# Two graph layers: masked eight-head attention, then three-hop attention-weighted diffusion

A Trainium2 kernel in raw Bass, and a series of changes to it. Each change is traced through the code, then its result is given.

The kernel walks over the graphs of a batch and, in each `step`, runs layer 0 of one graph beside layer 1 of the graph before it; `FIRST`, `FULL` and `LAST` are the plans for the start, the loop and the end. Every engine has its own instruction stream, and the four compute engines go through the same `SLOTS`, in which the 32 attention units (eight heads by four row tiles) and the other jobs are placed. A unit's scores pass from TensorE to a maximum on VectorE, an exponential on ScalarE, a scaling on GpSimd, a transpose on TensorE and a split into high and low parts for the next product. `probs` rotates over three buffers, `score_bank` and `turned_bank` over two PSUM banks each, and the jobs over a ring of three banks. All order between engines comes from counted semaphores; those that count per graph are wrapped in `Signal`, and their totals rise by a fixed number per graph.

## The inputs

The reference program's inputs, by name, type and shape:

~~~text
x: float32 [16, 512, 256]
adj: float32 [16, 512, 512]
nodemask: bool [16, 512]
L0_gnn_W_qkv: float32 [256, 1536]
L0_gnn_W_out: float32 [512, 256]
L0_gnn_b_out: float32 [256]
L1_gnn_Wv: float32 [256, 256]
L1_gnn_bv: float32 [256]
L1_gnn_aw: float32 [512, 1]
L1_gnn_ab: float32 [1]
L1_gnn_Wk: float32 [3, 256, 256]
L1_gnn_bk: float32 [3, 256]
~~~

## The kernel

This version passes the check below. Parts that the changes do not touch are left out, as marked.

~~~python
from contextlib import ExitStack
import concourse.bass as bass
from concourse import mybir
P = 128
F32 = mybir.dt.float32
F32R = mybir.dt.float32r
BF16 = mybir.dt.bfloat16
U8 = mybir.dt.uint8
ALU = mybir.AluOpType
ACT = mybir.ActivationFunctionType
HEADS = 8
DH = 64
GAIN = 0.33
SCORE_SCALE = DH ** -0.5
SLOPE = 0.2
EPS_NORM = 1e-5
EPS_SUM = 1e-12
MASKED = 1e30
LOWEST = -3.0e38
LAYER0_JOBS = [
    (-1, "x_transpose", 0), (-1, "x_transpose", 1), (-1, "query", 0), (-1, "key", 0),
    (0, "value", 0), (1, "value", 1), (2, "value", 2), (3, "value", 3),
# ... lines 23 to 34 left out
               (30, "head_split", 0), (30, "head_split", 1), (33, "head_split", 2), (35, "head_split", 3)]
LAYER1_SIDE = [(0, "moments0", 0), (1, "normalize0", 0),
               (9, "edge_score", 0), (9, "edge_score", 1), (10, "alpha_exp", 0), (10, "alpha_exp", 1),
               (11, "alpha_split", 0), (11, "alpha_split", 1), (11, "edge_score", 2), (11, "edge_score", 3),
               (12, "alpha_exp", 2), (12, "alpha_exp", 3), (13, "alpha_split", 2), (13, "alpha_split", 3),
               (21, "hop1_split", 0), (21, "hop1_split", 1), (27, "moments1", 0), (28, "normalize1", 0)]
SPLITS = ("x_transpose", "query", "key", "value", "mixed_value", "x1_transpose", "hop12",
          "edge_split", "head_split", "alpha_split", "hop1_split")
RING = 3
SLOTS = range(-1, 36)
class Plan:
    def __init__(self, layer0, layer1, offset):
        jobs = (LAYER0_JOBS if layer0 else []) + (LAYER1_JOBS if layer1 else [])
        side = (LAYER0_SIDE if layer0 else []) + (LAYER1_SIDE if layer1 else [])
        self.jobs = sorted(jobs, key=lambda j: j[0])
        self.layer0, self.layer1 = layer0, layer1
        self.slots = {slot: [j[1:] for j in self.jobs if j[0] == slot] for slot in SLOTS}
        self.side = {slot: [j[1:] for j in side if j[0] == slot] for slot in SLOTS}
        self.order = {j[1:]: n for n, j in enumerate(self.jobs)}
        self.bank = {j[1:]: (n + offset) % RING for n, j in enumerate(self.jobs)}
        split = [j for slot in SLOTS for j in self.side[slot] + self.slots[slot] if j[0] in SPLITS]
        self.split = {j: n for n, j in enumerate(split)}
FULL = Plan(True, True, 0)
FIRST = Plan(True, False, (-len(LAYER0_JOBS)) % RING)
LAST = Plan(False, True, 0)
assert len(FULL.jobs) % RING == 0
class Signal:
    def __init__(self, sem, first, full):
        self.sem, self.first, self.full = sem, first, full
    def total(self, step, count, unit=1):
        if isinstance(step, int):
            return ((0 if step == 0 else self.first + (step - 1) * self.full) + count) * unit
        assert self.first + count > 0, "a wait on a register must be on a value above zero"
        return step * (self.full * unit) + (self.first - self.full + count) * unit
    def wait(self, eng, step, count, unit=1):
        value = self.total(step, count, unit)
        if not isinstance(value, int) or value > 0:
            eng.wait_ge(self.sem, value)
def graph_layers(nc, x, adj, nodemask, w_qkv, w_out, b_out, w_v, b_v, att_w, att_b, w_k, b_k, out):
    B, N, D = x.shape
    NT = N // P
    KT = D // P
    HD = HEADS * DH
    HT = HD // P
    PAIRS = HEADS // 2
    UNITS = HEADS * NT
    HOPS = w_k.shape[0]
    BUFS = 3
    assert NT == 4 and KT == 2 and HT == 4 and HOPS == 3 and N == 512
    ctx = ExitStack()
    with ctx:
        def sb(name, shape, dt=F32):
            return ctx.enter_context(nc.sbuf_tensor(name, shape, dt))
        def sem(name):
            return ctx.enter_context(nc.semaphore(name))
        def every(name, count):
            return Signal(sem(name), count, count)
        def layer1_only(name, count):
            return Signal(sem(name), 0, count)
# ... lines 94 to 119 left out
        hop1 = sb("hop1", [P, NT, D])
        hop_hi, hop_lo = sb("hop_hi", [P, NT, D + 2], F32R), sb("hop_lo", [P, NT, D + 2], F32R)
        target_score = sb("target_score", [P, NT])
        alpha_inv = sb("alpha_inv", [P, NT])
        alpha_sum = sb("alpha_sum", [P, NT])
        stats0, stats1 = sb("stats0", [P, NT, 6]), sb("stats1", [P, NT, 6])
        mean0, mean1 = sb("mean0", [P, NT, 2]), sb("mean1", [P, NT, 2])
        var0, var1 = sb("var0", [P, NT]), sb("var1", [P, NT])
        rstd0, rstd1 = sb("rstd0", [P, NT]), sb("rstd1", [P, NT])
        wait_carrier = sb("wait_carrier", [P, 1])
        ident = sb("ident", [P, P])
        neg_half = sb("neg_half", [P, NT])
        mask_col = sb("mask_col", [P, B * NT])
        wqkv_hi = sb("wqkv_hi", [P, KT, 3, HD], F32R)
        wqkv_lo = sb("wqkv_lo", [P, KT, 3, HD], F32R)
        wout_hi, wout_lo = sb("wout_hi", [P, HT, D], F32R), sb("wout_lo", [P, HT, D], F32R)
        wmix_hi, wmix_lo = sb("wmix_hi", [P, KT, D], F32R), sb("wmix_lo", [P, KT, D], F32R)
        w12_hi, w12_lo = sb("w12_hi", [P, KT, 2 * D], F32R), sb("w12_lo", [P, KT, 2 * D], F32R)
        w0_hi, w0_lo = sb("w0_hi", [P, KT, D + 2], F32R), sb("w0_lo", [P, KT, D + 2], F32R)
        wsrc_hi, wsrc_lo = sb("wsrc_hi", [P, KT, P], F32R), sb("wsrc_lo", [P, KT, P], F32R)
        b_out_all = sb("b_out_all", [P, D])
        bk_sum = sb("bk_sum", [P, D])
        score_const = sb("score_const", [P, 1])
        def flat(t):
            return t[:, :, :].rearrange("p a b -> p (a b)")
        wqkv_raw = [flat(adj_t)[:, 0:3 * HD], flat(adj_in)[:, 0:3 * HD]]
        wk_raw = flat(heads)[:, 0:KT * HOPS * D].rearrange("p (t k d) -> p t k d", t=KT, k=HOPS)
        ones = flat(heads)[:, KT * HOPS * D:KT * HOPS * D + P]
        ones_pairs = ones[:, 0:2 * NT].rearrange("p (t o) -> p t o", t=NT)
        wout = mix
        wv_raw = hop1[:, 0:KT, :]
        wv1_t = hop1[:, KT:2 * KT, :]
        wvh = flat(x1).rearrange("p (t n) -> p t n", t=KT)
        wvh_t = y
        wmix_raw = edge[:, 0, :].rearrange("p (t d) -> p t d", t=KT)
        bv_rep = edge[:, 1, 0:KT * P].rearrange("p (t m) -> p t m", t=KT)
        src_rep = edge[:, 1, KT * P:2 * KT * P].rearrange("p (t m) -> p t m", t=KT)
        bk_raw = flat(probs)[:, 0:HOPS * D].rearrange("p (k d) -> p k d", k=HOPS)
        small = probs[:, 2, :]
        att_cols = small[:, 0:4].rearrange("p (g o) -> p g o", o=1)
        bv_cols = small[:, 4:6].rearrange("p (g o) -> p g o", o=1)
# ... lines 161 to 166 left out
        bank = [ctx.enter_context(nc.psum_tensor(f"job_bank{i}", [P, 512], F32)) for i in range(RING)]
        score_bank = [ctx.enter_context(nc.psum_tensor(f"score_bank{i}", [P, 512], F32)) for i in range(2)]
        turned_bank = [ctx.enter_context(nc.psum_tensor(f"turned_bank{i}", [P, 512], F32)) for i in range(2)]
        out_bank = ctx.enter_context(nc.psum_tensor("out_bank", [P, 512], F32))
# ... lines 171 to 204 left out
        x_bias_written = every("x_bias_written", 1)
        job_done = Signal(sem("job_done"), len(FIRST.jobs), len(FULL.jobs))
        high_written = Signal(sem("high_written"), len(FIRST.split), len(FULL.split))
        split_written = Signal(sem("split_written"), len(FIRST.split), len(FULL.split))
        scores_done = every("scores_done", UNITS)
        max_written = every("max_written", UNITS)
        exp_bias_written = every("exp_bias_written", UNITS)
        exp_written = every("exp_written", UNITS)
        inv_written = every("inv_written", UNITS)
        probs_written = every("probs_written", UNITS)
        probs_turned = every("probs_turned", UNITS)
        turned_high = every("turned_high", UNITS)
        turned_split = every("turned_split", UNITS)
        head_done = every("head_done", HEADS)
        head_low_copied = every("head_low_copied", HEADS)
        head_written = every("head_written", HEADS)
        edge_exp_written = every("edge_exp_written", NT)
        edge_written = every("edge_written", NT)
        adj_part_written = every("adj_part_written", NT)
        mix_written = every("mix_written", 2)
        moments0 = layer1_only("moments0", 2 * NT + 1)
        rstd0_written = layer1_only("rstd0_written", 1)
        x1_written = layer1_only("x1_written", NT)
# ... lines 228 to 253 left out
        def f32(t):
            return t.bitcast(F32)
        def halves(b):
            return b[:, :].rearrange("p (a d) -> p a d", a=2)
# ... lines 258 to 279 left out
            def loaded_once():
                sp.wait_ge(wqkv_loaded, 16 * KT)
# ... lines 282 to 303 left out
            def store_graph(s, g):
                loaded_once()
                out_written.wait(sp, s, 1)
                sp.dma_start(out[bass.ds(g, 1)].rearrange("b (t p) d -> p (b t) d", p=P), y[:, :, :]
                             ).then_inc(out_stored.sem, 16)
# ... lines 309 to 318 left out
        def _(pe):
            def split_product(dst, pairs, first=True):
                for n, (a_hi, a_lo, b_hi, b_lo) in enumerate(pairs):
                    nc.tensor.matmul(dst, a_hi, b_hi, start=(n == 0), stop=False)
                    nc.tensor.matmul(dst, a_hi, b_lo, start=False, stop=False)
                    last = nc.tensor.matmul(dst, a_lo, b_hi, start=False, stop=(n == len(pairs) - 1))
                return last
            pe.wait_ge(ident_written, 1)
            pe.wait_ge(setup_dve, MASK_ROWS_STEP)
            nc.tensor.transpose(bank[0][:, 0:B * NT], mask_rows, ident[0:B * NT, 0:B * NT]).then_inc(setup_pe, 1)
            pe.wait_ge(setup_act, 2)
            for t in range(HT):
                for c in range(KT):
# ... lines 332 to 334 left out
            last.then_inc(setup_pe, 1)
            pe.wait_ge(wv_loaded, 16)
            for t in range(KT):
                for c in range(KT):
                    last = nc.tensor.transpose(score_bank[0][:, t * D + c * P:t * D + (c + 1) * P],
                                               wv_raw[:, c, t * P:(t + 1) * P], ident[:, :])
            last.then_inc(setup_pe, 1)
            pe.wait_ge(setup_dve, PROJ_READY_STEP)
            for c in range(KT):
                for t in range(HT):
# ... lines 345 to 354 left out
            last.then_inc(setup_pe, 1)
            pe.wait_ge(setup_dve, SETUP_DVE_STEPS)
            def bank_read(plan, name, index):
                if name in SPLITS:
                    return split_written, plan.split[name, index] + 1
                return {"adj_transpose": edge_exp_written, "adj_product": adj_part_written,
                        "out_product": mix_written, "hop0": hop0_written, "source_score": edge_score_written,
                        "diffuse2": hop1_written, "diffuse1": hops_summed
                        }[name], NT if name == "source_score" else index + 1
            def begin(plan, s, name, index):
                n = plan.order[name, index] - RING
                if n >= 0:
                    signal, count = bank_read(plan, *plan.jobs[n][1:])
                    signal.wait(pe, s, count)
                elif not isinstance(s, int) or s > 0:
                    signal, count = bank_read(FULL, *LAYER0_JOBS[n][1:])
                    signal.wait(pe, s - 1, count)
                return bank[plan.bank[name, index]]
            def split_ready(plan, s, name, index):
                split_written.wait(pe, s, plan.split[name, index] + 1)
            def tile(index):
                return slice(index * P, (index + 1) * P)
            def job(plan, s, name, index):
                done = job_done.sem
                b = begin(plan, s, name, index)
                if name in ("x_transpose", "x1_transpose", "adj_transpose"):
                    if index == 0:
                        if name == "x_transpose":
                            x_loaded.wait(pe, s, 1, 16)
                        elif name == "adj_transpose":
                            adj_loaded.wait(pe, s, 1, 16)
                        else:
                            x1_written.wait(pe, s, NT)
                    src = {"x_transpose": x_in, "x1_transpose": x1, "adj_transpose": adj_in}[name]
                    for t in range(NT):
# ... lines 390 to 442 left out
            def score(s, plan, u):
                h, i = divmod(u, NT)
                pair, rows = h // 2, slice((h % 2) * DH, (h % 2 + 1) * DH)
                if i == 0 and h % 2 == 0:
                    split_ready(plan, s, "key", pair)
                max_written.wait(pe, s, u - 1)
                split_product(score_bank[u % 2][:, :],
                              [(q_hi[rows, pair % 2, tile(i)], q_lo[rows, pair % 2, tile(i)],
                                k_hi[rows, pair % 2, :], k_lo[rows, pair % 2, :])]).then_inc(scores_done.sem, 1)
            def turn(s, u):
                probs_written.wait(pe, s, u + 1)
                turned_split.wait(pe, s, u - 1)
                for j in range(NT):
                    last = nc.tensor.transpose(turned_bank[u % 2][:, tile(j)], probs[:, u % BUFS, tile(j)], ident[:, :])
                last.then_inc(probs_turned.sem, 1)
            def weigh(s, plan, h):
                if h == 0:
                    split_ready(plan, s, "value", NT - 1)
                head_written.wait(pe, s, h)
                turned_split.wait(pe, s, NT * h + NT)
                for j in range(NT):
                    both = value[:, j, h, :, :].rearrange("p a d -> p (a d)")
                    nc.tensor.matmul(out_bank[:, :], both, turned_hi[:, j, :], start=(j == 0), stop=False)
                    last = nc.tensor.matmul(out_bank[:, :], both, turned_lo[:, j, :], start=False, stop=(j == NT - 1))
                last.then_inc(head_done.sem, 1)
            def step(s, plan):
                for slot in SLOTS:
                    if plan.layer0 and 0 <= slot < UNITS:
                        score(s, plan, slot)
                    for name, index in plan.slots[slot]:
                        job(plan, s, name, index)
                    if plan.layer0 and slot % NT == 2 and 0 <= slot // NT - 1 < HEADS:
                        weigh(s, plan, slot // NT - 1)
                    if plan.layer0 and 0 <= slot - 2 < UNITS:
                        turn(s, slot - 2)
            step(0, FIRST)
            with pe.Fori(1, B) as s:
                step(s, FULL)
            step(B, LAST)
        @block.scalar
        def _(act):
            for t in range(KT):
                act.wait_ge(wqkv_loaded, 16 * KT)
                cols = wqkv_raw[t].rearrange("p (h i d) -> p i h d", h=HEADS, i=3)
                nc.scalar.activation(wvh[:, t, :].rearrange("p (h d) -> p h d", h=HEADS), cols[:, 2], ACT.Copy
                                     ).then_inc(setup_act, 1)
            for t in range(KT):
                cols = wqkv_raw[t].rearrange("p (h i d) -> p i h d", h=HEADS, i=3)
                for i in range(3):
                    nc.scalar.activation(wqkv_hi[:, t, i, :].rearrange("p (h d) -> p h d", h=HEADS), cols[:, i],
                                         ACT.Copy).then_inc(setup_hi, 1)
            act.wait_ge(wk_loaded, 16 * KT)
            for t in range(KT):
                nc.scalar.activation(w12_hi[:, t, :].rearrange("p (k d) -> p k d", k=2), wk_raw[:, t, 1:3, :],
                                     ACT.Copy).then_inc(setup_hi, 1)
            for t in range(KT):
                act.wait_ge(setup_dve, ATT_PROJ_STEP)
                nc.scalar.activation(w0_hi[:, t, 0:D], wk_raw[:, t, 0, :], ACT.Copy).then_inc(setup_hi, 1)
                nc.scalar.activation(w0_hi[:, t, D:D + 2], att_proj[:, t, :], ACT.Copy).then_inc(setup_hi, 1)
                nc.scalar.activation(wsrc_hi[:, t, :], src_rep[:, t, :], ACT.Copy).then_inc(setup_hi, 1)
                nc.scalar.activation(wmix_hi[:, t, :], wmix_raw[:, t, :], ACT.Copy).then_inc(setup_hi, 1)
            for t in range(HT):
                nc.scalar.activation(wout_hi[:, t, :], wout[:, t, :], ACT.Copy).then_inc(setup_hi, 1)
            act.wait_ge(setup_dve, SETUP_DVE_STEPS)
            def split(plan, s, name, index):
                if name in plan_banks:
                    job_done.wait(act, s, plan.order[name, index] + 1)
                elif name == "edge_split":
                    edge_written.wait(act, s, index + 1)
                    if index == 0 and plan.layer1:
                        job_done.wait(act, s, plan.order["diffuse1", NT - 1] + 1)
                elif name == "alpha_split":
                    alpha_written.wait(act, s, index + 1)
                elif name == "hop1_split":
                    hop1_written.wait(act, s, 2 * index + 2)
                    job_done.wait(act, s, plan.order["diffuse2", NT - 1] + 1)
                elif name == "head_split":
                    head_written.wait(act, s, 2 * index + 2)
                    scores_done.wait(act, s, UNITS - 2 * NT if index < 2 else UNITS)
                if name == "mixed_value":
                    b = bank[plan.bank[name, index]]
# ... lines 524 to 534 left out
            def job(plan, s, name, index):
                if name in SPLITS:
                    split(plan, s, name, index)
                elif name == "adj_transpose":
                    b = bank[plan.bank[name, index]]
                    job_done.wait(act, s, plan.order[name, index] + 1)
                    nc.scalar.activation(adj_t[:, index, :], b[:, :], ACT.Copy)
                    if index >= 2:
                        split_written.wait(act, s, plan.split["edge_split", index - 2] + 1)
                    nc.scalar.activation(edge[:, index % 2, :], b[:, :], ACT.Exp, scale=-1.0
                                         ).then_inc(edge_exp_written.sem, 1)
                elif name == "edge_score":
                    job_done.wait(act, s, plan.order["source_score", 0] + 1)
                    hop0_written.wait(act, s, NT)
                    if index >= 2:
                        split_written.wait(act, s, plan.split["alpha_split", index - 2] + 1)
                    nc.scalar.activation(edge[:, index % 2, :], bank[plan.bank["source_score", 0]][:, :], ACT.Identity,
                                         bias=target_score[:, index:index + 1]).then_inc(edge_score_written.sem, 1)
                elif name == "alpha_exp":
                    leaky_written.wait(act, s, index + 1)
                    nc.scalar.activation(edge[:, index % 2, :], edge[:, index % 2, :], ACT.Exp
                                         ).then_inc(alpha_exp_written.sem, 1)
            def exponent(s, u):
                i, half = u % NT, probs[:, u % BUFS, :]
                exp_bias_written.wait(act, s, u + 1)
                nc.scalar.activation(half, half, ACT.Exp, bias=exp_bias[:, u % 2:u % 2 + 1],
                                     scale=row_scale[:, i:i + 1], accum_out=row_sum[:, i:i + 1]
                                     ).then_inc(exp_written.sem, 1)
            def turned(ap_of, u):
                return ap_of[:, :, (u % NT) * P:(u % NT + 1) * P]
            def split_turned(s, u):
                probs_turned.wait(act, s, u + 1)
                head_done.wait(act, s, u // NT)
                nc.scalar.activation(turned(turned_hi, u), turned_bank[u % 2][:, :].rearrange("p (j i) -> p j i", j=NT),
                                     ACT.Copy).then_inc(turned_high.sem, 1)
            def take_head(s, h):
                rows = slice((h % 2) * DH, (h % 2 + 1) * DH)
                head_done.wait(act, s, h + 1)
                nc.scalar.activation(heads[rows, h // 2, :], out_bank[DH:2 * DH, :], ACT.Copy
                                     ).then_inc(head_low_copied.sem, 1)
            def step(s, plan):
                for slot in SLOTS:
                    if plan.layer0 and 0 <= slot < UNITS:
                        exponent(s, slot)
                    if plan.layer0 and slot % NT == 3 and 0 <= slot // NT - 1 < HEADS:
                        take_head(s, slot // NT - 1)
                    for name, index in plan.side[slot] + plan.slots[slot]:
                        job(plan, s, name, index)
                    if plan.layer0 and 0 <= slot - 2 < UNITS:
                        split_turned(s, slot - 2)
            step(0, FIRST)
            with act.Fori(1, B) as s:
                step(s, FULL)
            step(B, LAST)
        @block.vector
        def _(dve):
            setup = [0]
            def link(instruction):
                setup[0] += 1
                instruction.then_inc(setup_dve, 1)
                dve.wait_ge(setup_dve, setup[0])
# ... lines 596 to 639 left out
            for t in range(KT):
                for lo, raw, high in ((w0_lo[:, t, 0:D], wk_raw[:, t, 0, :], w0_hi[:, t, 0:D]),
# ... lines 642 to 644 left out
                    hi += 1
                    dve.wait_ge(setup_hi, hi)
                    link(nc.vector.tensor_tensor(lo, raw, f32(high), ALU.subtract))
            for t in range(HT):
                hi += 1
                dve.wait_ge(setup_hi, hi)
                link(nc.vector.tensor_tensor(wout_lo[:, t, :], wout[:, t, :], f32(wout_hi[:, t, :]), ALU.subtract))
            link(nc.vector.tensor_tensor(bk_sum[:, :], bk_raw[:, 0, :], bk_raw[:, 1, :], ALU.add))
            link(nc.vector.tensor_tensor(bk_sum[:, :], bk_sum[:, :], bk_raw[:, 2, :], ALU.add))
            link(nc.vector.tensor_copy(hop_hi[:, :, D:D + 2], ones_pairs))
            link(nc.vector.tensor_scalar(hop_lo[:, :, D:D + 2], ones_pairs, 0.0, None, ALU.mult))
            link(nc.vector.memset(neg_half[:, :], -0.5))
            assert setup[0] == SETUP_DVE_STEPS, setup[0]
            def masks(s):
                exp_written.wait(dve, s, 0)
                col = mask_col[:, bass.ds(s * NT, NT)]
                nc.vector.tensor_copy(row_mask[:, :], col)
                nc.vector.tensor_scalar(row_scale[:, :], col, SCORE_SCALE, None, ALU.mult)
                nc.vector.tensor_scalar(row_neg_scale[:, :], col, -SCORE_SCALE, None, ALU.mult
                                        ).then_inc(row_masks_written.sem, 1)
                mask_loaded.wait(dve, s, 1, 16)
                nc.vector.tensor_scalar(column_bias[:, :], mask_in[:, :], -1.0, MASKED, ALU.add, ALU.mult
                                        ).then_inc(mask_read.sem, 1)
                mask_read.wait(dve, s, 1)
                row_masks_written.wait(dve, s, 1)
            def score_max(s, u):
                i = u % NT
                scores_done.wait(dve, s, u + 1)
                probs_turned.wait(dve, s, u - 1 if u < 2 else u - 2)
                nc.vector.memset(wait_carrier[:, :], 0.0)
                nc.vector.tensor_tensor_reduce(
                    out=probs[:, u % BUFS, :], in0=score_bank[u % 2][:, :], in1=column_bias[:, :], scale=1.0,
                    scalar=LOWEST, op0=ALU.add, op1=ALU.max, accum_out=row_max[:, u % 2:u % 2 + 1]
                ).then_inc(max_written.sem, 1)
                max_written.wait(dve, s, u + 1)
                nc.vector.tensor_tensor(exp_bias[:, u % 2:u % 2 + 1], row_max[:, u % 2:u % 2 + 1],
                                        row_neg_scale[:, i:i + 1], ALU.mult).then_inc(exp_bias_written.sem, 1)
            def invert_sum(s, u):
                i = u % NT
                exp_written.wait(dve, s, u + 1)
                nc.vector.reciprocal(row_inv[:, i:i + 1], row_sum[:, i:i + 1]).then_inc(inv_written.sem, 1)
            def split_turned(s, u):
                cols = slice((u % NT) * P, (u % NT + 1) * P)
                turned_high.wait(dve, s, u + 1)
                nc.vector.tensor_tensor(turned_lo[:, :, cols], turned_bank[u % 2][:, :].rearrange("p (j i) -> p j i", j=NT),
                                        f32(turned_hi[:, :, cols]), ALU.subtract).then_inc(turned_split.sem, 1)
            def take_head(s, h):
                rows = slice((h % 2) * DH, (h % 2 + 1) * DH)
                head_low_copied.wait(dve, s, h + 1)
                nc.vector.tensor_tensor(heads[rows, h // 2, :], out_bank[0:DH, :], heads[rows, h // 2, :], ALU.add
                                        ).then_inc(head_written.sem, 1)
            def moments(s, src, written, stats, mean, var, signal):
                for t in range(NT):
                    written(t)
                    nc.vector.bn_stats(stats[:, t, :], src[:, t, :]).then_inc(signal.sem, 1)
                signal.wait(dve, s, NT)
                nc.vector.memset(wait_carrier[:, :], 0.0)
                for t in range(NT):
                    nc.vector.bn_aggr(mean[:, t, :], stats[:, t, :]).then_inc(signal.sem, 1)
                signal.wait(dve, s, 2 * NT)
                nc.vector.tensor_scalar(var[:, :], mean[:, :, 1], EPS_NORM, None, ALU.add).then_inc(signal.sem, 1)
            def split(plan, s, name, index):
                high_written.wait(dve, s, plan.split[name, index] + 1)
                if name == "mixed_value":
                    b = bank[plan.bank[name, index]]
# ... lines 710 to 719 left out
            def normalize(s, src, dst, mean, rstd, written):
                for t in range(NT):
                    nc.vector.tensor_scalar(dst[:, t, :], src[:, t, :], mean[:, t, 0:1], rstd[:, t:t + 1],
                                            ALU.subtract, ALU.mult).then_inc(written, 1)
            def job(plan, s, name, index):
                if name in SPLITS:
                    split(plan, s, name, index)
                elif name == "moments0":
                    moments(s, mix, lambda t: mix_written.wait(dve, s, 0), stats0, mean0, var0, moments0)
                elif name == "normalize0":
                    rstd0_written.wait(dve, s, 1)
# ... lines 731 to 739 left out
                elif name == "edge_score":
                    half = edge[:, index % 2, :]
                    edge_score_written.wait(dve, s, index + 1)
                    nc.vector.scalar_tensor_tensor(out=half, in0=half, scalar=SLOPE, in1=half,
                                                   op0=ALU.mult, op1=ALU.max).then_inc(leaky_written.sem, 1)
                elif name == "adj_product":
                    job_done.wait(dve, s, plan.order[name, index] + 1)
# ... lines 747 to 751 left out
                elif name == "out_product":
# ... lines 753 to 755 left out
                    nc.vector.tensor_tensor(mix[:, rows, :], halves(bank[plan.bank[name, index]]), mix[:, rows, :],
                                            ALU.add).then_inc(mix_written.sem, 1)
                elif name == "hop0":
                    b = bank[plan.bank[name, index]]
# ... lines 760 to 763 left out
                    nc.vector.tensor_tensor(target_score[:, index:index + 1], b[:, D:D + 1], score_const[:, :],
                                            ALU.add).then_inc(hop0_written.sem, 1)
                elif name == "diffuse2":
                    b = bank[plan.bank[name, index]]
# ... lines 768 to 774 left out
                    nc.vector.scalar_tensor_tensor(
                        out=hop1[:, index, :], in0=b[:, 0:D], scalar=alpha_inv[:, index:index + 1],
                        in1=hop1[:, index, :], op0=ALU.mult, op1=ALU.add).then_inc(hop1_written.sem, 1)
                elif name == "diffuse1":
                    job_done.wait(dve, s, plan.order[name, index] + 1)
                    nc.vector.scalar_tensor_tensor(
                        out=y[:, index, :], in0=bank[plan.bank[name, index]][:, 0:D],
                        scalar=alpha_inv[:, index:index + 1], in1=y[:, index, :], op0=ALU.mult, op1=ALU.add
                    ).then_inc(hops_summed.sem, 1)
                    hops_summed.wait(dve, s, index + 1)
                    nc.vector.scalar_tensor_tensor(out=y[:, index, :], in0=y[:, index, :], scalar=0.0,
                                                   in1=x1[:, index, :], op0=ALU.max, op1=ALU.add
                                                   ).then_inc(y_written.sem, 1)
            def step(s, plan):
                if plan.layer0:
                    masks(s)
                for slot in SLOTS:
                    if plan.layer0 and 0 <= slot < UNITS:
                        score_max(s, slot)
                    if plan.layer0 and 0 <= slot - 1 < UNITS:
                        invert_sum(s, slot - 1)
                    if plan.layer0 and slot % NT == 3 and 0 <= slot // NT - 1 < HEADS:
                        take_head(s, slot // NT - 1)
                    for name, index in plan.side[slot] + plan.slots[slot]:
                        job(plan, s, name, index)
                    if plan.layer0 and 0 <= slot - 2 < UNITS:
                        split_turned(s, slot - 2)
            step(0, FIRST)
            with dve.Fori(1, B) as s:
# ... lines 804 to 806 left out
        def _(pool):
            nc.gpsimd.memset(ones, 1.0).then_inc(const_written, 1)
            pool.wait_ge(const_written, 1)
            nc.gpsimd.affine_select(out=ident[:, :], in_=ones, compare_op=ALU.is_equal, fill=0.0, base=0,
                                    pattern=[[-1, P]], channel_multiplier=1).then_inc(ident_written, 1)
            pool.wait_ge(small_loaded, 16 * 5)
            pool.wait_ge(setup_dve, SETUP_DVE_STEPS)
            def reciprocal_root(s, moments, rstd, var, signal):
                moments.wait(pool, s, 2 * NT + 1)
                nc.gpsimd.tensor_tensor(rstd[:, :], var[:, :], neg_half[:, :], ALU.pow).then_inc(signal.sem, 1)
            def normalize(s, u):
                i = u % NT
                inv_written.wait(pool, s, u + 1)
                nc.gpsimd.tensor_tensor(probs[:, u % BUFS, :], probs[:, u % BUFS, :],
                                        row_inv[:, i:i + 1].broadcast_to([P, N]), ALU.mult
                                        ).then_inc(probs_written.sem, 1)
            def add_bias(s, plan, t):
                if t == 0:
                    x_loaded.wait(pool, s, 1, 16)
                    if plan.layer1:
                        x1_written.wait(pool, s, NT)
                last = nc.gpsimd.tensor_tensor(mix[:, t, :], x_in[:, t, :], b_out_all[:, :], ALU.add)
                if t == NT - 1:
                    last.then_inc(x_bias_written.sem, 1)
            def step(s, plan):
                for slot in SLOTS:
                    if plan.layer0 and 0 <= slot - 1 < UNITS:
                        normalize(s, slot - 1)
                    if plan.layer0 and 5 <= slot < 5 + NT:
                        add_bias(s, plan, slot - 5)
                    for name, index in plan.side[slot] + plan.slots[slot]:
                        half = edge[:, index % 2, :]
                        if name == "moments0":
                            reciprocal_root(s, moments0, rstd0, var0, rstd0_written)
                        elif name == "moments1":
                            reciprocal_root(s, moments1, rstd1, var1, rstd1_written)
                        elif name == "alpha_exp":
                            alpha_exp_written.wait(pool, s, index + 1)
                            nc.gpsimd.tensor_tensor(half, half, adj_t[:, index, :], ALU.mult
                                                    ).then_inc(alpha_written.sem, 1)
                        elif name == "adj_transpose":
                            edge_exp_written.wait(pool, s, index + 1)
                            nc.gpsimd.tensor_tensor(half, half, adj_t[:, index, :], ALU.add
                                                    ).then_inc(edge_written.sem, 1)
# ... lines 851 to 854 left out
MASK_ROWS_STEP = 1
PROJ_READY_STEP = MASK_ROWS_STEP + 4 + 2 + 1 + 1 + 4 + 1
ATT_PROJ_STEP = PROJ_READY_STEP + 1 + 2 + 2 + 2
SETUP_DVE_STEPS = ATT_PROJ_STEP + 6 + 2 + 8 + 4 + 2 + 3
_INS = ['x', 'adj', 'nodemask', 'L0_gnn_W_qkv', 'L0_gnn_W_out', 'L0_gnn_b_out', 'L1_gnn_Wv', 'L1_gnn_bv',
        'L1_gnn_aw', 'L1_gnn_ab', 'L1_gnn_Wk', 'L1_gnn_bk']
def kernel(**inputs):
# ... lines 862 to 867 left out
    for name in _INS:
        a = _np.ascontiguousarray(inputs[name])
        arrays[f"in_{name}_dram"] = a
        args.append(nc.dram_tensor(f"in_{name}_dram", a.shape, _mybir.dt.from_np(a.dtype), kind="ExternalInput").ap())
    shape = inputs["x"].shape
    args.append(nc.dram_tensor("out_0_dram", shape, _mybir.dt.float32, kind="ExternalOutput").ap())
# ... lines 874 to 877 left out
~~~

## The check

Each version is built for the chip and then run in the instruction-level simulator with its race detector on. The run must end, and the outputs must be finite and agree with the reference within bounds. A version can fail by a data race (a PSUM bank conflict among them), a semaphore race, a deadlock, NaN or inf, wrong values, a read of memory that it has not written, or a refusal by the build. The simulator fills memory that was never written with NaN and refuses most reads of bytes that still belong to an earlier tile.

## Change 1, to the kernel above

~~~diff
--- before.py
+++ after.py
@@ -145,7 +145,6 @@
         wqkv_raw = [flat(adj_t)[:, 0:3 * HD], flat(adj_in)[:, 0:3 * HD]]
         wk_raw = flat(heads)[:, 0:KT * HOPS * D].rearrange("p (t k d) -> p t k d", t=KT, k=HOPS)
         ones = flat(heads)[:, KT * HOPS * D:KT * HOPS * D + P]
-        ones_pairs = ones[:, 0:2 * NT].rearrange("p (t o) -> p t o", t=NT)
         wout = mix
         wv_raw = hop1[:, 0:KT, :]
         wv1_t = hop1[:, KT:2 * KT, :]
@@ -651,8 +650,8 @@
                 link(nc.vector.tensor_tensor(wout_lo[:, t, :], wout[:, t, :], f32(wout_hi[:, t, :]), ALU.subtract))
             link(nc.vector.tensor_tensor(bk_sum[:, :], bk_raw[:, 0, :], bk_raw[:, 1, :], ALU.add))
             link(nc.vector.tensor_tensor(bk_sum[:, :], bk_sum[:, :], bk_raw[:, 2, :], ALU.add))
-            link(nc.vector.tensor_copy(hop_hi[:, :, D:D + 2], ones_pairs))
-            link(nc.vector.tensor_scalar(hop_lo[:, :, D:D + 2], ones_pairs, 0.0, None, ALU.mult))
+            link(nc.vector.tensor_scalar(hop_hi[:, :, D:D + 2], mix[:, :, 0:2], 0.0, 1.0, ALU.mult, ALU.add))
+            link(nc.vector.tensor_scalar(hop_lo[:, :, D:D + 2], mix[:, :, 0:2], 0.0, None, ALU.mult))
             link(nc.vector.memset(neg_half[:, :], -0.5))
             assert setup[0] == SETUP_DVE_STEPS, setup[0]
             def masks(s):
~~~

The change removes the view `ones_pairs` and computes columns `D:D + 2` of `hop_hi` and `hop_lo` from `mix[:, :, 0:2]`, multiplied by zero, with one added for `hop_hi`. Two things are to be checked: whether `mix[:, :, 0:2]` holds written, finite values that nothing overwrites while both instructions read it, and whether the `link` count still equals `SETUP_DVE_STEPS`.

The line `wout = mix` makes both names one buffer. The four linked `wout_lo` instructions just before read `wout[:, t, :]` for t from 0 to 3, and the kernel asserts `NT == 4` and `HT == 4`, so `mix[:, :, 0:2]` lies wholly inside bytes that VectorE has already read as loaded weights. They are finite inputs, so times 0.0 gives a zero of either sign, and plus 1.0 gives one: `hop_hi` and `hop_lo` receive the ones and zeros that `ones_pairs` gave. The printed writers of `mix` come later. GpSimd's `add_bias` stands behind `pool.wait_ge(setup_dve, SETUP_DVE_STEPS)`, and VectorE's own `out_product` is issued after the setup. Since `link` increments `setup_dve` on completion and waits for the count, that total is reached only when both reads have ended.

Two linked instructions are replaced by two linked instructions. The last term of `SETUP_DVE_STEPS`, the 3, still counts `hop_hi`, `hop_lo` and the `neg_half` memset, so the assertion holds, and TensorE, ScalarE and GpSimd wait for a total that VectorE reaches.

Verdict: it passes the check.

Result: the version passed the check.

## Change 2, to the kernel above

This one passes the check and is taken as given; a later change starts from it.

~~~diff
--- before.py
+++ after.py
@@ -41,7 +41,8 @@
 SPLITS = ("x_transpose", "query", "key", "value", "mixed_value", "x1_transpose", "hop12",
           "edge_split", "head_split", "alpha_split", "hop1_split")
 RING = 3
-SLOTS = range(-1, 36)
+SLOTS = range(-3, 38)
+UNITS_END = 32
 class Plan:
     def __init__(self, layer0, layer1, offset):
         jobs = (LAYER0_JOBS if layer0 else []) + (LAYER1_JOBS if layer1 else [])
~~~

## Change 3, on top of change 1

~~~diff
--- before.py
+++ after.py
@@ -127,6 +127,7 @@
         var0, var1 = sb("var0", [P, NT]), sb("var1", [P, NT])
         rstd0, rstd1 = sb("rstd0", [P, NT]), sb("rstd1", [P, NT])
         wait_carrier = sb("wait_carrier", [P, 1])
+        pool_carrier = sb("pool_carrier", [P, 1])
         ident = sb("ident", [P, P])
         neg_half = sb("neg_half", [P, NT])
         mask_col = sb("mask_col", [P, B * NT])
@@ -816,9 +817,9 @@
             def normalize(s, u):
                 i = u % NT
                 inv_written.wait(pool, s, u + 1)
-                nc.gpsimd.tensor_tensor(probs[:, u % BUFS, :], probs[:, u % BUFS, :],
-                                        row_inv[:, i:i + 1].broadcast_to([P, N]), ALU.mult
-                                        ).then_inc(probs_written.sem, 1)
+                nc.gpsimd.tensor_tensor(pool_carrier[:, :], row_inv[:, i:i + 1], neg_half[:, 0:1], ALU.mult)
+                nc.gpsimd.tensor_scalar(probs[:, u % BUFS, :], probs[:, u % BUFS, :], row_inv[:, i:i + 1], 1.0,
+                                        ALU.mult, ALU.mult).then_inc(probs_written.sem, 1)
             def add_bias(s, plan, t):
                 if t == 0:
                     x_loaded.wait(pool, s, 1, 16)
~~~

The change makes `normalize` on GpSimd scale `probs` by a `tensor_scalar` with `row_inv` as per-partition scalar, preceded by a small `tensor_tensor` that reads `row_inv` into the new buffer `pool_carrier`. Two things are to be checked: whether the `tensor_scalar` takes its `row_inv` column after `inv_written` covers the unit, and whether the `pool_carrier` instruction, which increments no semaphore, is ordered against later writes of `row_inv` and `pool_carrier`.

`inv_written.wait(pool, s, u + 1)` stands in front of both GpSimd instructions. VectorE's `reciprocal` raises that semaphore on completion, itself behind `exp_written`. The `tensor_scalar` thus finds its `row_inv` column and its `probs` slice written, and it still increments `probs_written`.

The first `tensor_tensor` writes all of `pool_carrier` and carries no `then_inc` of its own. Slot 1 issues it for unit 0 and slot 2 for unit 1, into the same bytes. The second one waits for `inv_written` at 2. That comes from `invert_sum(1)`, behind `exponent(1)`, behind `score_max(1)`, whose waits on other engines are `scores_done` at 2 and `probs_turned` at 0. Nothing on that path passes through `probs_written` or any other GpSimd increment issued after the first write, so the two writes of `pool_carrier` are unordered. A `row_inv` column is rewritten first for unit 4, which is later.

A chip would not be harmed by this: the Trainium skill's page "GPSIMD Engine Reference" states that each core serves the same 16 partitions and starts an instruction after finishing its share of the last, and nothing reads `pool_carrier`.

Verdict: it fails with a data race.

Result: the version failed with a data race.

~~~text
RaceCondition: Single-core race (core 0)
WRITE(pool_carrier) without proper synchronization with prior op WRITE(pool_carrier) which is Pool instruction #8, but this WRITE is only synchronized with Pool instructions through #7.
Prior Instruction I-4240 :  PL TensorTensor wait:S[inv_written]>=1 out=[dt.float32@pool_carrier_set:[[1, 128], [1, 1]]] in=[dt.float32@row_inv_set:[[4, 128], [1, 1]], dt.float32@neg_half_set:[[4, 128], [1, 1]]] op=AluOpType.mult 
Current Instruction I-4243 :  PL TensorTensor wait:S[inv_written]>=2 out=[dt.float32@pool_carrier_set:[[1, 128], [1, 1]]] in=[dt.float32@row_inv_set+1:[[4, 128], [1, 1]], dt.float32@neg_half_set:[[4, 128], [1, 1]]] op=AluOpType.mult 
~~~

## Change 4, on top of change 2

~~~diff
--- before.py
+++ after.py
@@ -53,7 +53,10 @@
         self.side = {slot: [j[1:] for j in side if j[0] == slot] for slot in SLOTS}
         self.order = {j[1:]: n for n, j in enumerate(self.jobs)}
         self.bank = {j[1:]: (n + offset) % RING for n, j in enumerate(self.jobs)}
-        split = [j for slot in SLOTS for j in self.side[slot] + self.slots[slot] if j[0] in SPLITS]
+        self.taken = {slot: [] for slot in SLOTS}
+        for slot, *j in self.jobs:
+            self.taken[slot + 1 if 0 <= slot < UNITS_END else slot].append(tuple(j))
+        split = [j for slot in SLOTS for j in self.side[slot] + self.taken[slot] if j[0] in SPLITS]
         self.split = {j: n for n, j in enumerate(split)}
 FULL = Plan(True, True, 0)
 FIRST = Plan(True, False, (-len(LAYER0_JOBS)) % RING)
@@ -81,7 +84,7 @@
     UNITS = HEADS * NT
     HOPS = w_k.shape[0]
     BUFS = 3
-    assert NT == 4 and KT == 2 and HT == 4 and HOPS == 3 and N == 512
+    assert UNITS == UNITS_END and NT == 4 and KT == 2 and HT == 4 and HOPS == 3 and N == 512
     ctx = ExitStack()
     with ctx:
         def sb(name, shape, dt=F32):
@@ -216,7 +219,7 @@
         probs_turned = every("probs_turned", UNITS)
         turned_high = every("turned_high", UNITS)
         turned_split = every("turned_split", UNITS)
-        head_done = every("head_done", HEADS)
+        half_done = every("half_done", 2 * HEADS)
         head_low_copied = every("head_low_copied", HEADS)
         head_written = every("head_written", HEADS)
         edge_exp_written = every("edge_exp_written", NT)
@@ -456,26 +459,30 @@
                 for j in range(NT):
                     last = nc.tensor.transpose(turned_bank[u % 2][:, tile(j)], probs[:, u % BUFS, tile(j)], ident[:, :])
                 last.then_inc(probs_turned.sem, 1)
-            def weigh(s, plan, h):
-                if h == 0:
+            def weigh(s, plan, h, half):
+                if h == 0 and half == 0:
                     split_ready(plan, s, "value", NT - 1)
-                head_written.wait(pe, s, h)
-                turned_split.wait(pe, s, NT * h + NT)
+                if half == 0:
+                    head_written.wait(pe, s, h)
+                turned_split.wait(pe, s, NT * h + 2 * half + 2)
+                cols = slice(half * 2 * P, (half + 1) * 2 * P)
                 for j in range(NT):
                     both = value[:, j, h, :, :].rearrange("p a d -> p (a d)")
-                    nc.tensor.matmul(out_bank[:, :], both, turned_hi[:, j, :], start=(j == 0), stop=False)
-                    last = nc.tensor.matmul(out_bank[:, :], both, turned_lo[:, j, :], start=False, stop=(j == NT - 1))
-                last.then_inc(head_done.sem, 1)
+                    nc.tensor.matmul(out_bank[:, cols], both, turned_hi[:, j, cols], start=(j == 0), stop=False)
+                    last = nc.tensor.matmul(out_bank[:, cols], both, turned_lo[:, j, cols], start=False,
+                                            stop=(j == NT - 1))
+                last.then_inc(half_done.sem, 1)
             def step(s, plan):
                 for slot in SLOTS:
+                    if plan.layer0 and 0 <= slot - 2 < UNITS:
+                        turn(s, slot - 2)
                     if plan.layer0 and 0 <= slot < UNITS:
                         score(s, plan, slot)
                     for name, index in plan.slots[slot]:
                         job(plan, s, name, index)
-                    if plan.layer0 and slot % NT == 2 and 0 <= slot // NT - 1 < HEADS:
-                        weigh(s, plan, slot // NT - 1)
-                    if plan.layer0 and 0 <= slot - 2 < UNITS:
-                        turn(s, slot - 2)
+                    h, half = divmod(slot - 5, NT)
+                    if plan.layer0 and half % 2 == 0 and 0 <= h < HEADS:
+                        weigh(s, plan, h, half // 2)
             step(0, FIRST)
             with pe.Fori(1, B) as s:
                 step(s, FULL)
@@ -565,24 +572,24 @@
                 return ap_of[:, :, (u % NT) * P:(u % NT + 1) * P]
             def split_turned(s, u):
                 probs_turned.wait(act, s, u + 1)
-                head_done.wait(act, s, u // NT)
+                half_done.wait(act, s, u // 2 - 1)
                 nc.scalar.activation(turned(turned_hi, u), turned_bank[u % 2][:, :].rearrange("p (j i) -> p j i", j=NT),
                                      ACT.Copy).then_inc(turned_high.sem, 1)
             def take_head(s, h):
                 rows = slice((h % 2) * DH, (h % 2 + 1) * DH)
-                head_done.wait(act, s, h + 1)
+                half_done.wait(act, s, 2 * h + 2)
                 nc.scalar.activation(heads[rows, h // 2, :], out_bank[DH:2 * DH, :], ACT.Copy
                                      ).then_inc(head_low_copied.sem, 1)
             def step(s, plan):
                 for slot in SLOTS:
-                    if plan.layer0 and 0 <= slot < UNITS:
-                        exponent(s, slot)
-                    if plan.layer0 and slot % NT == 3 and 0 <= slot // NT - 1 < HEADS:
-                        take_head(s, slot // NT - 1)
-                    for name, index in plan.side[slot] + plan.slots[slot]:
+                    if plan.layer0 and slot % NT == 0 and 0 <= slot // NT - 2 < HEADS:
+                        take_head(s, slot // NT - 2)
+                    for name, index in plan.side[slot] + plan.taken[slot]:
                         job(plan, s, name, index)
                     if plan.layer0 and 0 <= slot - 2 < UNITS:
                         split_turned(s, slot - 2)
+                    if plan.layer0 and 0 <= slot < UNITS:
+                        exponent(s, slot)
             step(0, FIRST)
             with act.Fori(1, B) as s:
                 step(s, FULL)
@@ -790,6 +797,8 @@
                 if plan.layer0:
                     masks(s)
                 for slot in SLOTS:
+                    if plan.layer0 and 0 <= slot - 3 < UNITS:
+                        split_turned(s, slot - 3)
                     if plan.layer0 and 0 <= slot < UNITS:
                         score_max(s, slot)
                     if plan.layer0 and 0 <= slot - 1 < UNITS:
~~~

The change splits `weigh` into two column halves counted by `half_done`, reorders the TensorE and ScalarE steps, takes ScalarE jobs from `plan.taken`, and adds `split_turned(s, slot - 3)` on VectorE. Two things are to be checked: whether VectorE increments `turned_split` exactly once per unit, and whether VectorE's walk over `plan.slots` increments `split_written` in the order `plan.split` numbers from `plan.taken`.

VectorE's `step` gains `split_turned(s, slot - 3)` at the start of a slot, while `split_turned(s, slot - 2)` at its end stays. Unit 0 is therefore split at the end of slot 2 and again as the first instruction of slot 3. Both calls write columns 0 to 127 of `turned_lo` and wait only for `turned_high` at 1, which the first call already found met. No wait on `turned_split` stands between them. The Trainium skill's page "VectorE: DVE Perf Modes" states that the drain between two such instructions is not a data-visibility fence, and no semaphore shows the second call that the first write of `turned_lo` has ended. `turned_split` also rises by 64 per graph where `UNITS` is 32, and `weigh`, waiting for 2, is released by unit 0 alone.

`plan.taken` moves each job of slots 0 to 31 to the slot after its own, so the jobs keep their order among themselves. VectorE still walks `plan.slots`, and only a side split could change places with the jobs of the slot in front of it. The printed layer 0 side splits, `head_split`, lie at slots 30 to 35; the repeat on `turned_lo` is met in slot 3.

Verdict: it fails with a data race.

Result: the version failed with a data race.

~~~text
RaceCondition: Single-core race (core 0)
WRITE(turned_lo) without proper synchronization with prior op WRITE(turned_lo) which is DVE instruction #72, but this WRITE is only synchronized with DVE instructions through #69.
Prior Instruction I-3136 : DVE TensorTensor wait:S[turned_high]>=1 out=[dt.float32r@turned_lo_set:[[2048, 128], [512, 4], [1, 128]]] in=[dt.float32@turned_bank0_set:[[512, 128], [1, 512]], dt.float32@turned_hi_set:[[2048, 128], [512, 4], [1, 128]]] op=AluOpType.subtract  update:S[turned_split]++1
Current Instruction I-3138 : DVE TensorTensor wait:S[turned_high]>=1 out=[dt.float32r@turned_lo_set:[[2048, 128], [512, 4], [1, 128]]] in=[dt.float32@turned_bank0_set:[[512, 128], [1, 512]], dt.float32@turned_hi_set:[[2048, 128], [512, 4], [1, 128]]] op=AluOpType.subtract  update:S[turned_split]++1
~~~
